# A change to a kernel

A Trainium2 kernel in raw Bass. Each change is traced through the code before it is run; then its result is given, and at the end why.

## The inputs

From the reference program:

~~~python
kernel_name = 'mk_macaron_d4_jaxref_r8_22bfd1'
~~~

The reference program's inputs, by name, type and shape:

~~~text
L0_attn_x: float32 [4, 1024, 128]
L0_attn_qkv_w: float32 [128, 384]
L0_attn_qkv_b: float32 [384]
L0_attn_out_w: float32 [128, 128]
L0_attn_out_b: float32 [128]
L0_attn_g_attn: float32 [128]
L0_attn_b_attn: float32 [128]
L0_attn_g1: float32 [128]
L0_attn_b1: float32 [128]
L0_attn_g2: float32 [128]
L0_attn_b2: float32 [128]
L0_attn_w_ctx: float32 [128, 128]
L0_attn_w_x: float32 [128, 128]
L0_attn_b_inl: float32 [128]
L0_attn_ff_w1: float32 [128, 512]
L0_attn_ff_b1: float32 [512]
L0_attn_ff_w2: float32 [512, 128]
L0_attn_ff_b2: float32 [128]
L0_ffn_w_gate: float32 [352, 128]
L0_ffn_w_up: float32 [352, 128]
L0_ffn_w_down: float32 [128, 352]
L1_attn_W_qkv: float32 [128, 384]
L1_attn_b_qkv: float32 [384]
L1_attn_W_out: float32 [128, 128]
L1_attn_b_out: float32 [128]
L1_ffn_gate_w: float32 [8, 128]
L1_ffn_gate_up_proj: float32 [8, 1024, 128]
L1_ffn_down_proj: float32 [8, 128, 512]
L2_attn_W_qkv: float32 [128, 384]
L2_attn_W_out: float32 [128, 128]
L2_ffn_shared_w1: float32 [512, 128]
L2_ffn_shared_w2: float32 [128, 512]
L2_ffn_experts_w1: float32 [8, 512, 128]
L2_ffn_experts_w2: float32 [8, 128, 512]
L2_ffn_gate_w: float32 [8, 128]
L3_attn_Wq: float32 [128, 128]
L3_attn_Wk: float32 [128, 128]
L3_attn_Wv: float32 [128, 128]
L3_attn_Wo: float32 [128, 128]
L3_ffn_w1_w: float32 [512, 128]
L3_ffn_w1_s: float32 [512]
L3_ffn_w2_w: float32 [512, 128]
L3_ffn_w2_s: float32 [512]
L3_ffn_h1_w: float32 [512, 512]
L3_ffn_h1_s: float32 [512]
L3_ffn_h2_w: float32 [512, 512]
L3_ffn_h2_s: float32 [512]
L3_ffn_w3_w: float32 [128, 512]
L3_ffn_w3_s: float32 [128]
~~~

## The kernel

This version passes the check below. Parts that the changes do not touch are left out, as marked.

~~~python
import collections
import itertools
from contextlib import ExitStack, contextmanager
import numpy as np
import concourse.bass as bass
from concourse import mybir
F32 = mybir.dt.float32
BF16 = mybir.dt.bfloat16
U32 = mybir.dt.uint32
F32R = mybir.dt.float32r
ALU = mybir.AluOpType
ACT = mybir.ActivationFunctionType
AX = mybir.AxisListType
P = 128
BATCH, SEQ = 4, 1024
TILES = BATCH * SEQ // P
CT = 4
CW = CT * P
# ... lines 19 to 27 left out
    def sem(self, name):
        s = self.counters.enter_context(self.nc.semaphore(f"{self.name}_{name}"))
        self.sems.append(s)
        return s
# ... lines 32 to 47 left out
        for before in USED:
# ... lines 49 to 52 left out
        self.eng, self.sem, self.at = eng, sem, 0
    def start(self, value):
        self.base, self.at = value, 0
# ... lines 56 to 65 left out
def tile_of(t, i, n=1):
    return t[:, bass.ds(i, n), :]
def upper(v, dst, src):
    return v.tensor_copy(dst.bitcast(F32R), src)
def lower(eng, dst, src, up):
    return eng.tensor_tensor(dst.bitcast(F32R), src, up, ALU.subtract)
def product(pe, out, lhs, rhs, start=True, stop=True):
    for k, (i, j) in enumerate(((0, 0), (0, 1), (1, 0))):
        mm = pe.matmul(out, lhs[i].bitcast(F32R), rhs[j].bitcast(F32R), start=start and k == 0, stop=stop and k == 2)
# ... lines 75 to 113 left out
class Front:
# ... lines 115 to 150 left out
        p.tensor_tensor(self.rstd[:, u, :], self.ve[:, u, :], self.g.mhalf[:, 0:CT], ALU.pow).then_inc(self.s_rstd, 1)
    def normalise(self, v, c, u, signal=True):
        if c == 0 and self.head:
            v.sem_inc(self.s_xn, 1)
            return
        v.wait_ge(self.s_rstd, c + 1)
        v.wait_ge(self.s_turned, c + 1)
        for k in range(CT):
            last = v.tensor_scalar(self.xn[:, u, k, :], flat(tile_of(self.g.x, c * CT + k)), self.mv[:, u, k, 0:1],
                                   self.rstd[:, u, k:k + 1], ALU.subtract, ALU.mult)
        if signal:
            last.then_inc(self.s_xn, 1)
        return last
    def turn(self, pe, c, u, source=None):
        pe.wait_ge(self.s_xn, c + 1)
        pe.wait_ge(self.s_copied, c + 1)
        for k in range(CT):
            last = pe.transpose(self.psT[:, k * P:(k + 1) * P], (source[:, u] if source else self.tiles(c))[:, k, :], self.g.ident[:])
        last.then_inc(self.s_turned, 1)
    def copy(self, a, c, u, scale=1.0, bias=0.0):
        a.wait_ge(self.s_turned, c + 3)
        a.activation(self.xT[:, u, :], self.psT[:], ACT.Identity, bias=bias, scale=scale).then_inc(self.s_copied, 1)
    def ready(self, pe, c):
        pe.wait_ge(self.s_copied, c + 2)
TOPK, EXPERTS = 2, 8
GT = 8
GROUPS_T = TILES // GT
SLOTS = TILES * TOPK + EXPERTS - 1
PAIRED = TILES * TOPK
# ... lines 180 to 185 stand in the diff
        self.table = sb("route_table", [P, sum(widths)])
        ends = list(itertools.accumulate(widths))
        self.before, self.slot, self.trash, self.steps, self.lower, self.lane, self.inside, self.token = (
            self.table[:, e - w:e] for e, w in zip(ends, widths))
        self.lower = self.lower.rearrange("p (a b) -> p a b", b=8)
        self.beforeb = sb("before_bf16", [P, P], BF16)
        self.laneb = sb("lane_bf16", [P, P], BF16)
        self.slotb = sb("slot_bf16", [P, SLOTS], BF16)
        self.ones = sb("ones_bf16", [P, P], BF16)
def sparse_stage(nc, g, name, parts, w_all, w_down, gate_w, gated, lines, room, xrows, ys, loaded, prefetch=None, ahead=0):
    st = Stage(nc, name)
    took = taken_head(g)
    head = Head(st, g, ahead) if ahead else None
    r = g.routes
    shared = not gated
    halves = 2 if gated else 1
    T, E = TILES, EXPERTS
    W = E * HID
# ... lines 204 to 211 stand in the diff
    lanes = room[:, 2048:2048 + GT * P].bitcast(BF16).rearrange("p (u k n) -> p u k n", u=2, k=GT)
    cells = room[:, 3072:3072 + GT * 2 * SLOTS].bitcast(BF16).rearrange("p (u k n) -> p u k n", u=2, k=GT)
    left = room[:, 4208 + YB * P:]
    def scratch(name, *shape):
        nonlocal left
        n = int(np.prod(shape))
        if left.shape[1] < n:
            return st.sb(name, [P, *shape])[:]
        taken, left = left[:, 0:n], left[:, n:]
        dims = "abc"[:len(shape)]
        return taken.rearrange(f"p ({' '.join(dims)}) -> p {' '.join(dims)}", **dict(zip(dims, shape)))
    XT = CHUNKS if shared else 2
    xT = st.sb("xT", [P, XT, CW])[:] if shared else h
    stats = st.sb("ln_stats", [P, GROUPS_T, GT, 6])
    mv = st.sb("ln_mv", [P, GROUPS_T, GT, 2])
    ve = st.sb("ln_ve", [P, GROUPS_T, GT])
    rstd = st.sb("ln_rstd", [P, GROUPS_T, GT])
    t1, t2, ones, oq = scratch("t1", T, E), scratch("t2", T, E), scratch("ones", TOPK, T, E), scratch("oq", TOPK, T, E)
    count, inc, over, step = scratch("count", E, T), scratch("inc", E, T), scratch("over", E, T), scratch("step", SLOTS, 7)
    tops = st.sb("tops", [P, TOPK, T])
    pick = st.sb("pick", [P, T])
    diff = st.sb("diff", [P, T])
    fall = st.sb("fall", [P, T])
    share = st.sb("share", [P, T])
    weight = st.sb("weight", [P, TOPK, T])
    tot = st.sb("tot", [P, E], BF16)
    tiles_e = st.sb("tiles_e", [P, E])
    tri = st.sb("tri", [P, E, E])
    prev = st.sb("prev", [P, E])
# ... lines 241 to 244 left out
    f1, f2, f3, f4 = (st.sb(f"f{i}", [P, SLOTS]) for i in range(4))
    rowi = st.sb("row_index", [P, SLOTS], U32)
    dest = st.sb("dest_index", [P, SLOTS], U32)
    woff = st.sb("woff", [P, SLOTS], U32)
    x_hi, x_lo = st.sb("x_hi", [P, 2, P]), st.sb("x_lo", [P, 2, P])
    h_all = st.sb("h_all", [P, 2, CW]) if shared else None
    bank = [st.ps(f"bank{i}") for i in range(8)]
    ps_g, ps_p, ps_t, ps_l = bank[0], bank[3], bank[4:6], bank[6]
    ps_d = [bank[1 + c % 2 if c < 4 else 1] for c in range(CHUNKS)]
    A, B, psH = (bank[0:2], (bank[2], bank[7]), bank[4:6]) if gated else (bank[4:6], None, bank[6:8])
    psX, psY = bank[3], bank[6] if gated else bank[2]
    (s_stats, s_mv, s_ve, s_rstd, s_xn, s_stored, s_turned, s_copied, s_logits, s_chain, s_fall, s_tot, s_cells, s_table,
     s_wl) = (st.sem(n) for n in (
        "stats", "mv", "ve", "rstd", "xn", "stored", "turned", "copied", "logits", "chain", "fall", "tot", "cells", "table",
        "w_loaded"))
    s_sup, s_sh, s_sdn, s_sadd = (st.sem(n) for n in ("sh_up", "sh_h", "sh_down", "sh_added"))
    s_xt, s_xhi, s_xlo, s_gate, s_up, s_silu, s_h, s_ht, s_hc, s_down, s_y = (
        st.sem(n) for n in ("x_turned", "x_hi", "x_lo", "gate", "up", "silu", "h", "h_turned", "h_copied", "down", "y"))
# ... lines 263 to 267 left out
    s_row, s_sc = g.s_row[R], g.s_scattered
    rows0 = [g.sparse_runs % 2 * 16 * len(range(i, SLOTS, R)) for i in range(R)]
    outs0 = [g.sparse_runs * 16 * len(range(i, SLOTS, YB)) for i in range(YB)]
# ... lines 271 to 279 left out
    with st.block() as block:
        @block.sync
        def _(sp):
# ... lines 283 to 292 left out
            for i in range(YB):
                sp.wait_ge(s_sc[i], outs0[i] + 16 * len(range(i, SLOTS, YB)))
# ... lines 295 to 300 left out
                    sp.dma_start(both[:, c % 4, rank], src[:, rank]).then_inc(s_yl[c % 4], 16)
        @block.gpsimd
        def _(p):
            def power(i):
                if i == 0 and took:
                    p.sem_inc(s_ve, 1)
                    p.sem_inc(s_rstd, 1)
                    return
                p.wait_ge(s_mv, i + 1)
                p.tensor_tensor(ve[:, i, :], mv[:, i, :, 1], g.eps[:], ALU.add).then_inc(s_ve, 1)
                p.wait_ge(s_ve, i + 1)
                p.tensor_tensor(rstd[:, i, :], ve[:, i, :], g.mhalf[:], ALU.pow).then_inc(s_rstd, 1)
            for i in range(GROUPS_T):
                power(i)
            p.wait_ge(s_chain, DIFF)
            p.tensor_tensor(fall[:], g.inv_e[:, 0:1].to_broadcast([P, T]), diff[:], ALU.pow).then_inc(s_fall, 1)
            p.wait_ge(s_chain, PLACED)
            for n in range(GROUPS_T * TOPK):
                if n >= 2:
                    p.wait_ge(s_table, n - 1)
                for k in OTHERS:
                    j = n * GT + k
                    last = p.tensor_scalar(lanes[:, n % 2, k, :], r.laneb[:], lo[:, j:j + 1], None, ALU.is_equal)
                last.then_inc(s_aside, 1)
            def gather(s):
                if s >= R:
                    p.wait_ge(s_xt, s - R + 1)
                p.indirect_dma_start(xr[:, s % R, :], None, xrows, bass.IndirectOffsetOnAxis(ap=rowi[:, s:s + 1], axis=0)).then_inc(s_row[s % R], 16)
            def scatter(s):
                p.wait_ge(s_y, s + 1)
# ... lines 331 to 343 stand in the diff
        @block.tensor
        def _(pe):
            def turn(c):
                pe.wait_ge(s_xn, c + 1)
                if c >= 2:
                    pe.wait_ge(s_copied, c - 1)
                for k in range(CT):
                    mm = pe.transpose(ps_t[c % 2][:, k * P:(k + 1) * P], group(c // 2)[:, c % 2 * CT + k, :], g.ident[:])
                mm.then_inc(s_turned, 1)
            def logits(c):
                pe.wait_ge(s_copied, c + 1)
                for k in range(CT):
                    at = (c * CT + k) * E
                    mm = pe.matmul(ps_l[:, at:at + E], xT[:, c % XT, k * P:(k + 1) * P], gate_w,
                                   start=(c == 0 and k == 0), stop=(k == CT - 1), skip_group_check=True)
                mm.then_inc(s_logits, 1)
            units = iter(range(UNITS))
            def all_down(i):
                c, j = i // 4, i % 4
                pe.wait_ge(s_sh, i + 1)
                if j == 0 and c >= 2:
                    pe.wait_ge(s_sadd, c - 1 if c <= 4 else c)
                for k in range(CT):
                    mm = pe.matmul(ps_d[c][:, k * P:(k + 1) * P], h_all[:, i % 2, k * P:(k + 1) * P],
                                   w_down[:, E * HID + j * P:E * HID + (j + 1) * P], start=(j == 0 and k == 0),
                                   stop=(j == 3 and k == CT - 1), skip_group_check=True)
                mm.then_inc(s_sdn, 1)
            def always(n):
                for i in itertools.islice(units, n):
# ... lines 373 to 375 left out
                    pe.matmul(ps_g[:], w_all[:, j * P:(j + 1) * P], xT[:, c, :], start=True, stop=True).then_inc(s_sup, 1)
                    if i and i != BEFORE:
                        all_down(i - 1)
                    if i == UNITS - 1:
                        all_down(i)
            for sem, n in loaded:
                pe.wait_ge(sem, n)
            turn(0)
            for c in range(CHUNKS):
                if c + 1 < CHUNKS:
                    turn(c + 1)
                logits(c)
                if c in EARLY:
                    always(1)
            always(CHOOSING)
            pe.wait_ge(s_chain, TOTAL)
            pe.matmul(ps_p[:, 0:E], r.beforeb[:], tot[:], start=True, stop=True)
            pe.matmul(ps_p[:, E:2 * E], r.ones[:], tot[:], start=True, stop=True).then_inc(s_tot, 1)
            always(PLACING)
            for n in range(GROUPS_T * TOPK):
                pe.wait_ge(s_aside, n + 1)
                pe.wait_ge(s_cells, n + 1)
                for k in range(GT):
                    mm = pe.matmul(ps_p[:, 2 * E:2 * E + 2 * SLOTS], lanes[:, n % 2, k, :], cells[:, n % 2, k, :],
                                   start=(n == 0 and k == 0), stop=(n == GROUPS_T * TOPK - 1 and k == GT - 1), skip_group_check=True)
                mm.then_inc(s_table, 1)
                if n + 1 < GROUPS_T * TOPK:
                    always(ASIDE)
            if shared:
# ... lines 405 to 416 stand in the diff
                for half, out in ((0, A), (1, B))[:halves]:
                    mm = product(pe, out[s % 2][:], (x_hi[:, s % 2, :], x_lo[:, s % 2, :]),
                                 [t[:, half * W:(half + 1) * W][:, bass.ds(at[s], HID)] for t in (up_hi, up_lo)])
                    mm.then_inc(s_up if half == halves - 1 else s_gate, 1)
            def turn_h(s):
                pe.wait_ge(s_h, s + 1)
                if s >= 2:
                    pe.wait_ge(s_hc, s - 1)
                for j in range(4):
                    mm = pe.transpose(psH[s % 2][:, j * P:(j + 1) * P], h[:, s % 2, j * P:(j + 1) * P], g.ident[:])
# ... lines 427 to 446 stand in the diff
                if s >= 2:
                    down(s - 2)
        @block.scalar
        def _(a):
            units = iter(range(UNITS))
            def copy(c):
                a.wait_ge(s_turned, c + 1)
                if c >= XT:
                    a.wait_ge(s_logits, c - XT + 1)
                a.activation(xT[:, c % XT, :], ps_t[c % 2][:], ACT.Identity).then_inc(s_copied, 1)
            def always(n):
                for i in itertools.islice(units, n):
                    a.wait_ge(s_sup, i + 1)
                    if i >= 2:
                        a.wait_ge(s_sdn, i - 1)
                    a.activation(h_all[:, i % 2, :], ps_g[:], ACT.Silu).then_inc(s_sh, 1)
            for c in range(CHUNKS):
                copy(c)
                if c - 1 in EARLY:
                    always(1)
            always(BEFORE - len(EARLY))
            def active(s):
                if gated:
                    a.wait_ge(s_gate, s + 1)
                    if s >= 2:
                        a.wait_ge(s_h, s - 1)
                    a.activation(silu[:, s % 2, :], A[s % 2][:], ACT.Silu).then_inc(s_silu, 1)
                else:
                    a.wait_ge(s_up, s + 1)
                    if s >= 2:
                        a.wait_ge(s_ht, s - 1)
                    a.activation(h[:, s % 2, :], A[s % 2][:], ACT.Silu).then_inc(s_h, 1)
            def copy_h(s):
                a.wait_ge(s_ht, s + 1)
                if s >= 2:
                    a.wait_ge(s_down, s - 1)
                a.activation(hT[:, s % 2, :], psH[s % 2][:], ACT.Identity).then_inc(s_hc, 1)
            def take_y(s):
# ... lines 485 to 491 stand in the diff
                if gated and 1 <= s <= SLOTS:
                    copy_h(s - 1)
                always(1)
                if s >= 2:
                    take_y(s - 2)
            a.wait_ge(s_chain, WEIGHTS)
            for c in range(CHUNKS):
                a.wait_ge(s_yl[c % 4], 16 * TOPK * (c // 4 + 1))
                for k in range(CT):
                    yk = both[:, c % 4, 1, k, :]
                    last = a.activation(yk, yk, ACT.Identity, scale=weight[:, 1, c * CT + k:c * CT + k + 1])
                last.then_inc(s_scaled, 1)
        @block.vector
        def _(v):
            link = Chain(v, s_chain)
            wide = [P, T, E]
            falling = g.falling[:, 0:E].unsqueeze(1).to_broadcast(wide)
            logit = ps_l[:, 0:T * E].rearrange("p (t e) -> p t e", e=E)
            def statistics(i):
                if i == 0 and took:
                    v.sem_inc(s_stats, 1)
                    v.sem_inc(s_mv, 1)
                    return
                for k in range(GT):
                    last = v.bn_stats(stats[:, i, k, :], flat(tile_of(g.x, i * GT + k)))
                last.then_inc(s_stats, 1)
                v.wait_ge(s_stats, i + 1)
                for k in range(GT):
                    last = v.bn_aggr(mv[:, i, k, :], stats[:, i, k, :])
# ... lines 521 to 563 left out
            link.then(v.tensor_tensor(tri[:], r.lower, tiles_e[:].unsqueeze(1).to_broadcast([P, E, E]), ALU.mult))
# ... lines 565 to 574 left out
            for n in range(GROUPS_T * TOPK):
                if n >= 2:
                    v.wait_ge(s_table, n - 1)
                for k in range(GT):
                    j = n * GT + k
                    if k not in OTHERS:
                        v.tensor_scalar(lanes[:, n % 2, k, :], r.laneb[:], lo[:, j:j + 1], None, ALU.is_equal)
                    last = v.tensor_scalar(cells[:, n % 2, k, 0:SLOTS], r.slotb[:], hi[:, j:j + 1], float(j + 1), ALU.is_equal, ALU.mult)
                last.then_inc(s_first, 1)
                v.wait_ge(s_first, n + 1)
                v.tensor_scalar(cells[:, n % 2, :, SLOTS:2 * SLOTS], cells[:, n % 2, :, 0:SLOTS], 0.0, r.token, ALU.is_gt, ALU.mult).then_inc(s_cells, 1)
                if shared and n in (0, 3, 6):
                    add(n // 3)
            link.at = PLACED
            v.wait_ge(s_table, GROUPS_T * TOPK)
            mark, token = ps_p[:, 2 * E:2 * E + SLOTS], ps_p[:, 2 * E + SLOTS:2 * E + 2 * SLOTS]
            link.then(v.tensor_scalar(f1[:], mark, PAIRED / 2 + 0.5, -float(T), ALU.is_gt, ALU.mult))
            link.then(v.scalar_tensor_tensor(f2[:], token, float(T), f1[:], ALU.mult, ALU.add))
            link.then(v.tensor_tensor(f2[:], mark, f2[:], ALU.add))
            link.then(v.tensor_scalar(rowi[:], f2[:], -1.0, 0.0, ALU.add, ALU.max))
            assert link.at == ROWS
            link.then(v.scalar_tensor_tensor(f3[:], mark, 0.5, r.trash, ALU.is_lt, ALU.mult))
            link.then(v.scalar_tensor_tensor(f4[:], token, float(PAIRED), f3[:], ALU.mult, ALU.add))
            link.then(v.scalar_tensor_tensor(dest[:], mark, -1.0, f4[:], ALU.add, ALU.add))
            assert link.at == DEST
            if shared:
                add(3)
            link.then(v.tensor_tensor(step[:], r.slot.unsqueeze(2).to_broadcast([P, SLOTS, 7]),
                                      prev[:, 1:E].unsqueeze(1).to_broadcast([P, SLOTS, 7]), ALU.is_ge))
            link.then(v.tensor_reduce(f1[:], step[:], AX.X, ALU.add))
            link.then(v.tensor_scalar(woff[:], f1[:], float(HID), None, ALU.mult))
            assert link.at == WOFF
            def halve_x(s):
# ... lines 608 to 616 stand in the diff
                if s >= 2:
                    v.wait_ge(s_ht, s - 1)
                v.tensor_tensor(h[:, s % 2, :], silu[:, s % 2, :], B[s % 2][:], ALU.mult).then_inc(s_h, 1)
            def copy_h(s):
                v.wait_ge(s_ht, s + 1)
# ... lines 622 to 633 stand in the diff
                    add(3 + s // 4)
                if s == 20:
                    v.wait_ge(s_fall, 1)
                    link.then(v.tensor_scalar(share[:], fall[:], 1.0, None, ALU.add))
                    link.then(v.reciprocal(share[:], share[:]))
                    link.then(v.tensor_tensor(fall[:], fall[:], share[:], ALU.mult))
                    link.then(v.tensor_scalar(weight[:, 0, :], share[:], 0.5, None, ALU.mult))
                    link.then(v.tensor_scalar(weight[:, 1, :], fall[:], 0.5, None, ALU.mult))
            def weighted(c, rank):
                for k in range(CT):
                    t = c * CT + k
                    xt = flat(tile_of(g.x, t))
                    last = v.scalar_tensor_tensor(xt, both[:, c % 4, rank, k, :], weight[:, rank, t:t + 1], xt, ALU.mult, ALU.add)
                return last
            for c in range(CHUNKS + 1):
                if c < CHUNKS:
                    v.wait_ge(s_yl[c % 4], 16 * TOPK * (c // 4 + 1))
                    weighted(c, 0).then_inc(s_pair, 1)
                if c:
                    v.wait_ge(s_pair, c)
                    v.wait_ge(s_scaled, c)
                    xc = tile_of(g.x, (c - 1) * CT, CT)
                    v.tensor_tensor(xc, xc, both[:, (c - 1) % 4, 1], ALU.add).then_inc(s_sum, 1)
                if c == AT and head:
                    v.wait_ge(s_sum, 2)
                    head.statistics(v)
                if c == AT + 2 and head:
                    head.normalise(v)
def ffn3_stage(nc, g, name, w, parts, loaded, out=None, ahead=0):
# ... lines 663 to 673 left out
    x_hi, x_lo = st.sb("x_hi", [P, 2, CW]), st.sb("x_lo", [P, 2, CW])
# ... lines 675 to 681 left out
    s_up, s_silu, s_down, s_y, s_back, s_summed = (st.sem(n) for n in ("up", "silu", "down", "y", "back", "summed"))
# ... lines 683 to 685 left out
    s_xhi, s_xlo = (st.sem(n) for n in ("x_hi", "x_lo"))
# ... lines 687 to 689 left out
    with st.block() as block:
# ... lines 691 to 715 left out
        def _(pe):
# ... lines 717 to 720 left out
            def pair(c, u, j):
                if j == 0:
                    pe.wait_ge(s_xlo, c + 1)
# ... lines 724 to 726 left out
                x = (x_hi[:, u, :], x_lo[:, u, :])
# ... lines 728 to 745 left out
            def back(c):
                pe.wait_ge(s_y, c + 1)
                for t in range(CT):
                    mm = pe.transpose(ps_d[:, t * P:(t + 1) * P], yT[:, t * P:(t + 1) * P], g.ident[:])
# ... lines 750 to 773 left out
        def _(a):
# ... lines 775 to 790 left out
            def scaled(c):
                a.wait_ge(s_down, c + 1)
                a.activation(yT[:], ps_d[:], ACT.Copy, scale=scale[:, 4 * FT:4 * FT + 1]).then_inc(s_y, 1)
# ... lines 794 to 809 left out
        def _(v):
            v.sem_inc(s_summed, 1)
            v.sem_inc(s_h[0], 1)
            def halve_x(c, u):
                v.wait_ge(f.s_copied, c + 2)
                upper(v, x_hi[:, u, :], f.xT[:, u, :]).then_inc(s_xhi, 1)
                v.wait_ge(s_xhi, c + 1)
                lower(v, x_lo[:, u, :], f.xT[:, u, :], x_hi[:, u, :]).then_inc(s_xlo, 1)
            def halve(c, m, j):
                v.wait_ge(s_h[m], c * FT + j + 1 + (FT if m else 1))
                upper(v, h_hi[m][:, j, :], h[m][:, j, :]).then_inc(s_hi[m], 1)
                v.wait_ge(s_hi[m], c * FT + j + 1)
                lower(v, h_lo[m][:, j, :], h[m][:, j, :], h_hi[m][:, j, :]).then_inc(s_lo[m], 1)
# ... lines 823 to 832 left out
            halve_x(0, 0)
# ... lines 834 to 836 left out
            halve_x(1, 1)
# ... lines 838 to 843 left out
            def body(c, u, last):
# ... lines 845 to 861 left out
                if left(c) >= 2:
                    halve_x(c + 2, u)
# ... lines 864 to 887 left out
def linear_stage(nc, g, name, w, tables, q_scale, floor, loaded, ahead=0):
# ... lines 889 to 910 left out
        st.sem(n) for n in ("q_up", "k_up", "v_up", "kv_added", "num", "o_turned", "out_up"))
    s_qe, s_qr, s_v, s_ke, s_kr, s_oc = (st.sem(n) for n in ("q_exp", "q_relu", "v_copied", "k_exp", "k_relu", "o_copied"))
    s_ones, s_qp, s_qd, s_kp, s_kd, s_qf, s_kf, s_cut, s_den, s_o, s_x = (
        st.sem(n) for n in ("ones", "q_parts", "q_turned", "k_parts", "k_turned", "qf", "kf", "cut", "den", "o", "x"))
# ... lines 915 to 918 left out
    def turned(c):
# ... lines 920 to 922 left out
    with st.block() as block:
# ... lines 924 to 1026 left out
        def _(pe):
# ... lines 1028 to 1061 left out
            def turn_o(c):
# ... lines 1063 to 1065 left out
                for t in range(CT):
                    mm = pe.transpose(turned(c)[:, t * P:(t + 1) * P], o[:, c % 2, t * P:(t + 1) * P], g.ident[:])
# ... lines 1068 to 1124 left out
        def _(a):
# ... lines 1126 to 1150 left out
            def copy_o(c):
                a.wait_ge(s_ot, c + 1)
                a.activation(oT[:, c % 2, :], turned(c), ACT.Copy).then_inc(s_oc, 1)
# ... lines 1154 to 1236 left out
def start_stage(nc, g, d, w_up, w_down, s_first, s_x):
# ... lines 1238 to 1243 left out
    bank = [st.ps(f"bank{i}") for i in range(3)]
    s_raw, s_down, s_clear, s_vec, s_q, s_turned, s_copied, s_ident, s_set = (
        st.sem(n) for n in ("raw", "raw_down", "clear", "vec", "q", "turned", "copied", "ident", "set"))
# ... lines 1247 to 1249 left out
    with st.block() as block:
        @block.sync
        def _(sp):
# ... lines 1253 to 1258 left out
            sp.dma_start(g.ident[:], d["ident"]).then_inc(s_ident, 16)
# ... lines 1260 to 1267 left out
        def _(v):
# ... lines 1269 to 1298 left out
            v.tensor_copy(g.identb[:], g.ident[:]).then_inc(s_set, 1)
# ... lines 1300 to 1305 left out
        def _(pe):
            pe.wait_ge(s_ident, 16)
            pe.wait_ge(s_q, 1)
            for i, (_, _, rows, at) in enumerate(turns):
                if i >= 3:
                    pe.wait_ge(s_copied, i - 2)
                pe.transpose(bank[i % 3][:, 0:rows], q[0:rows, at:at + P], g.ident[0:rows, 0:rows]).then_inc(s_turned, 1)
            pe.wait_ge(s_q, 2)
            for k, (at, rows) in enumerate(FFN0_CUTS):
                pe.wait_ge(s_copied, 4 + k)
                pe.transpose(bank[k % 3][0:rows, 0:P], q[:, WIDE + at:WIDE + at + rows], g.ident[:]).then_inc(s_turned, 1)
        @block.scalar
        def _(a):
# ... lines 1319 to 1321 left out
            for k, (at, rows) in enumerate(FFN0_CUTS):
                a.wait_ge(s_turned, 7 + k)
                a.copy(w_down[0:rows, k, :], bank[k % 3][0:rows, 0:P]).then_inc(s_copied, 1)
def ffn0_stage(nc, g, name, w_up, w_down, prefetch=None, ahead=0):
# ... lines 1326 to 1334 left out
    hT = st.sb("hT", [P, 2, 3 * P])
# ... lines 1336 to 1339 left out
    s_up, s_silu, s_h, s_ht, s_hc, s_dt, s_down, s_sum, s_zero = (
        st.sem(n) for n in ("up", "silu", "h", "h_turned", "h_copied", "down_tile", "down", "summed", "zeroed"))
# ... lines 1342 to 1344 left out
    with st.block() as block:
# ... lines 1346 to 1475 left out
        def _(pe):
# ... lines 1477 to 1482 left out
            def up(c, t):
                if c > last:
                    return
                f.ready(pe, c)
                pe.wait_ge(s_h, c * CT + t + 1)
                lhs = f.xT[:, c % 2, t * P:(t + 1) * P]
                pe.matmul(ps_g[t % 2][:, 0:FFN0], lhs, w_up[:, 0:FFN0], start=True, stop=True)
                pe.matmul(ps_u[t % 2][:, 0:FFN0], lhs, w_up[:, FFN0:2 * FFN0], start=True, stop=True).then_inc(s_up, 1)
            def down(c, t):
# ... lines 1492 to 1494 left out
                for k, (_, rows) in enumerate(FFN0_CUTS):
                    mm = pe.matmul(ps_d[:, t * P:(t + 1) * P], hT[0:rows, t % 2, k * P:(k + 1) * P], w_down[0:rows, k, :],
                                   start=(t == 0 and k == 0), stop=(t == CT - 1 and k == 2), skip_group_check=True)
                mm.then_inc(s_down if t == CT - 1 else s_dt, 1)
            def finish(c):
                fh.wait_done(pe, c)
                for t in range(CT):
                    pe.wait_ge(s_hc, c * CT + t + 1)
                    for k in range(3):
                        mm = pe.transpose(ps_h[:, k * P:(k + 1) * P], hq[:, t, k * P:(k + 1) * P], g.ident[:])
# ... lines 1505 to 1509 left out
            up(0, 0)
            up(0, 1)
            turn(1)
            up(0, 2)
            up(0, 3)
            up(1, 0)
            up(1, 1)
            turn(2)
            for c in range(CHUNKS):
                up(c + 1, 2)
                up(c + 1, 3)
                up(c + 2, 0)
                up(c + 2, 1)
# ... lines 1523 to 1525 left out
        def _(a):
# ... lines 1527 to 1546 left out
            for c in range(CHUNKS):
# ... lines 1548 to 1551 left out
                for t in range(CT):
                    a.wait_ge(s_ht, c * CT + t + 3)
                    a.copy(hT[:, t % 2, :], ps_h[:, 0:3 * P]).then_inc(s_hc, 1)
# ... lines 1555 to 1557 left out
        self.sem, self.names, self.per = sem, names, len(names)
# ... lines 1559 to 1601 left out
GH = 4
GROUPS = HEADS // GH
AHEAD = 2
TPB = SEQ // P
def fetch_rows(eng, dst, src, side, n, sem):
    b, hq = divmod(n, GROUPS)
    at = 0
# ... lines 1609 to 1614 left out
def qkv_stage(nc, g, name, w, affine, q_parts, k_parts, q_sb, k_sb, values, loaded):
# ... lines 1616 to 1619 left out
    rest = st.sb("rest", [P, 2, 2, CW])
    parts = st.sb("parts", [P, 2, 2, 3, CW], BF16)
    bank = [st.ps(n) for n in ("ps_q", "ps_k")]
    ps_v = st.ps("ps_v")
    last = CHUNKS - 1
    s_up, s_first, s_rest, s_second, s_third = ([st.sem(f"{n}_{x}") for x in "qk"] for n in ("up", "first", "rest", "second", "third"))
    s_vup, s_vout, s_once = (st.sem(n) for n in ("v_up", "v_out", "once"))
    s_stored = [st.sem(f"stored{u}") for u in range(2)]
    s_blank, s_fetched = st.sem("blank"), st.sem("fetched")
    def piece(side, j):
        return 2 - j if side else j
    with st.block() as block:
# ... lines 1632 to 1670 left out
        def _(v):
# ... lines 1672 to 1708 left out
            for c in range(CHUNKS):
# ... lines 1710 to 1714 left out
                for side, b in enumerate(("bq", "bk")):
                    v.wait_ge(s_first[side], c + 1)
                    v.scalar_tensor_tensor(rest[:, u, side, :], bank[side][:], w[b], parts[:, u, side, piece(side, 0), :],
# ... lines 1718 to 1724 left out
                for side in range(2):
                    v.wait_ge(s_second[side], c + 1)
                    v.tensor_tensor(parts[:, u, side, piece(side, 2), :], rest[:, u, side, :], parts[:, u, side, piece(side, 1), :], ALU.subtract).then_inc(s_third[side], 1)
# ... lines 1728 to 1751 left out
        def _(a):
# ... lines 1753 to 1758 left out
            for c in range(CHUNKS):
# ... lines 1760 to 1762 left out
                for side, b in enumerate(("bq", "bk")):
                    a.wait_ge(s_up[side], c + 1)
                    a.activation(parts[:, u, side, piece(side, 0), :], bank[side][:], ACT.Identity, bias=w[b]).then_inc(s_first[side], 1)
                if c + 2 <= last:
                    f.copy(a, c + 2, u, gain, bias)
                for side in range(2):
                    a.wait_ge(s_rest[side], c + 1)
                    a.activation(parts[:, u, side, piece(side, 1), :], rest[:, u, side, :], ACT.Copy).then_inc(s_second[side], 1)
# ... lines 1771 to 1775 left out
def core_stage(nc, g, name, causal, q_parts, k_parts, m_dram, q_sb, k_sb, values, att, weights=()):
# ... lines 1777 to 1797 left out
    units = list(itertools.product(range(PAIRED), range(TPB)))
# ... lines 1799 to 1817 left out
    def order():
        firsts = {n: [("first", n, u, i) for u in range(len(units)) for i in range(len(tiles(n, u)))] for n in range(N)}
        todo = []
        for n in range(N):
            late = firsts[n + 1][:4] if n + 1 < N else []
            early = firsts[n][4:] if n else firsts[n]
            todo += [*early, ("rows", n, 0, 0), *late[:2], ("turn", n, 0, 0), *late[2:], ("split", n, 0, 0)]
# ... lines 1825 to 1870 left out
        for n in range(N):
            seconds = itertools.product(range(N2), range(2))
            steps_done, chunks_done = itertools.count(n * N2 - lag), itertools.count(2 * n - 1)
# ... lines 1874 to 1902 left out
    bank = {e: i % len(one) for i, e in enumerate(ring)}
    earlier = {e: ring[i - len(one)] if i >= len(one) else None for i, e in enumerate(ring)}
# ... lines 1905 to 1909 left out
    place = {e: i for i, e in enumerate(events)}
# ... lines 1911 to 1913 left out
    assert all(place["first", *b[1:3], 1] < place[a] for a, b in zip(diffs[2:], diffs))
    def fetched(n):
        return 16 * ((LOADS if n % GROUPS >= AHEAD else 0) + (LOADS + 2) * (n // GROUPS))
    (s_first, s_read, s_row, s_rowT, s_left, s_neg, s_mst, s_mld, s_filled, s_wide, s_weighed, s_moved, s_turned, s_normed, s_rec, s_vals,
     s_zero, s_low, s_knegs) = (
        st.sem(n) for n in ("first", "first_read", "row", "row_turned", "left", "neg", "m_stored", "m_loaded", "filled", "wide", "weighed", "moved",
                            "turned", "normed", "recip", "vals", "zero", "low", "k_neg"))
# ... lines 1921 to 1923 left out
    with st.block() as block:
# ... lines 1925 to 1954 left out
        def _(p):
            p.memset(vals[:], 0.0).then_inc(s_zero, 1)
            p.wait_ge(s_zero, 1)
            def turn_sign(n):
                hq = n % GROUPS
                if n >= AHEAD:
                    p.wait_ge(s_loaded[hq], fetched(n))
# ... lines 1962 to 2000 left out
        def _(pe):
# ... lines 2002 to 2018 left out
            for e, later in itertools.zip_longest(work, work[1:]):
                what, n, k, i = e
                hq = n % GROUPS
                if what == "first":
# ... lines 2023 to 2025 left out
                    if k == i == 0 and n >= AHEAD:
                        pe.wait_ge(s_loaded[hq], fetched(n))
# ... lines 2028 to 2031 left out
                elif what == "diff":
# ... lines 2033 to 2039 left out
                    if causal:
                        for part, side in itertools.product(range(2), both):
# ... lines 2042 to 2055 left out
                elif what == "turn":
                    wait_bank(e)
                    pe.wait_ge(s_row, n + 1)
                    pe.matmul(one[bank[e]][0:GH * TPB, 0:P], mrow[:], g.ident[:], start=True, stop=True).then_inc(s_rowT, 1)
                    last = None
                elif what == "second":
# ... lines 2062 to 2068 left out
                    if mask:
                        for part, side in itertools.product(range(2), both):
# ... lines 2071 to 2092 left out
                elif what == "out":
                    wait_bank(e)
                    pe.wait_ge(s_moved, 2 * n + k + 1)
                    for t in range(CT):
                        mm = pe.transpose(one[bank[e]][:, t * P:(t + 1) * P], oT[:, k, t * P:(t + 1) * P], g.ident[:])
# ... lines 2098 to 2121 left out
        def _(v):
            v.memset(mx[:], -3.0e38).then_inc(s_low, 1)
            v.wait_ge(s_low, 1)
            for e in events:
# ... lines 2126 to 2146 left out
                elif what == "split":
# ... lines 2148 to 2150 left out
                    turned = one[bank["turn", n, 0, 0]][0:GH * TPB, 0:P]
                    v.tensor_scalar(nm[:, 0, :], turned, -1.0, None, ALU.mult).then_inc(s_neg, 1)
                    v.wait_ge(s_neg, n * 3 + 1)
                    v.scalar_tensor_tensor(left[:], turned, -1.0, nm[:, 0, :], ALU.mult, ALU.subtract).then_inc(s_left, 1)
# ... lines 2155 to 2166 left out
def project_stage(nc, g, name, att, w_out, b_out, prefetch=None):
# ... lines 2168 to 2173 left out
    s_taken, s_turned, s_copied, s_up, s_y, s_summed = (st.sem(n) for n in ("taken", "turned", "copied", "up", "y", "summed"))
    with st.block() as block:
# ... lines 2176 to 2182 left out
        def _(pe):
            pe.sem_inc(s_turned, 2)
            def turn(c, u):
                pe.wait_ge(s_taken, c + 1)
                pe.wait_ge(s_copied, c + 1)
                for t in range(CT):
                    mm = pe.transpose(ps_t[u][:, t * P:(t + 1) * P], taken[:, u, t, :], g.ident[:])
# ... lines 2190 to 2211 left out
        def _(v):
            v.sem_inc(s_summed, 2)
            def body(c, u, last):
                v.wait_ge(s_up, c + 3)
                v.tensor_tensor(y[:, u], ps_o[u][:].rearrange("p (t n) -> p t n", n=P), b_out.unsqueeze(1).to_broadcast([P, CT, P]),
                                ALU.add).then_inc(s_y, 1)
                v.wait_ge(s_y, c + 1)
# ... lines 2219 to 2221 left out
def finish0_stage(nc, g, name, att, w, ahead=0):
# ... lines 2223 to 2225 left out
    S, D, E, F = ([st.ps(f"{n}{a}") for a in range(2)] for n in "SDEF")
    z = st.sb("z", [P, 3, 2, CT, P])
    zn, zh = st.sb("zn", [P, 2, CT, P]), st.sb("zh", [P, 2, CT, P])
    aT, cT, first, qT, uT, hT = (st.sb(n, [P, 2, CW]) for n in ("aT", "cT", "t_first", "qT", "uT", "hT"))
# ... lines 2230 to 2236 left out
        st.sem(n) for n in ("set", "marked", "turn_att", "c_up", "ctx_up", "out_up", "turn_z", "u_up", "turn_s", "turn_h", "f1", "f2"))
    (s_at, s_ct, s_cc, s_so, s_t0, s_tanh, s_seed, s_ht, s_sf, s_gelu) = (
        st.sem(n) for n in ("aT", "cT", "ctx", "out_seed", "t_first", "tanh", "seed", "hT", "ff_seed", "gelu"))
    (s_z, s_z2, s_zn, s_t, s_q, s_z3, s_hn, s_y, s_x) = (
        st.sem(n) for n in ("z", "z2", "zn", "t", "q", "z3", "hn", "y", "x"))
# ... lines 2242 to 2259 left out
    with st.block() as block:
# ... lines 2261 to 2275 left out
        def _(pe):
            def turn_att(n):
                for a in two:
                    if n:
                        pe.wait_ge(s_t0, at(n - 1, a))
                    for t in range(CT):
                        mm = pe.transpose(F[a][:, t * P:(t + 1) * P], att[:, (n * 2 + a) * CT + t, :], g.ident[:])
# ... lines 2283 to 2298 left out
            def turn_z(n):
                for a in two:
                    pe.wait_ge(s_zn, at(n, a))
                    pe.wait_ge(s_z2, at(n, a))
                    for t in range(CT):
                        mm = pe.transpose(F[a][:, t * P:(t + 1) * P], zn[:, a, t, :], g.ident[:])
# ... lines 2305 to 2309 left out
            def turn_s(p):
                for a in two:
# ... lines 2312 to 2314 left out
                    for t in range(CT):
                        mm = pe.transpose(D[a][:, t * P:(t + 1) * P], state(ITERS, a)[:, t * P:(t + 1) * P], g.ident[:])
                    mm.then_inc(s_ts, 1)
            def turn_h(p):
                for a in two:
                    pe.wait_ge(s_hn, at(p, a))
                    pe.wait_ge(s_z3, at(p, a))
                    for t in range(CT):
                        mm = pe.transpose(D[a][:, t * P:(t + 1) * P], zh[:, a, t, :], g.ident[:])
                    mm.then_inc(s_th, 1)
            def feed(p, a):
                for j in range(FT):
# ... lines 2327 to 2330 left out
                    pe.matmul(D[j % 2][:], w["ff1"][:, j * P:(j + 1) * P], hT[:, a, :], start=True, stop=True).then_inc(s_f1, 1)
# ... lines 2332 to 2375 left out
        def _(s):
# ... lines 2377 to 2380 left out
            def copy_c(n):
                for a in two:
                    s.wait_ge(s_c, at(n, a))
                    s.activation(cT[:, a, :], F[a][:], ACT.Identity, bias=w["b_out_col"]).then_inc(s_ct, 1)
            def keep(n):
                for a in two:
                    s.wait_ge(s_cx, at(n, a))
                    s.activation(ctx[:, n % 2, a, :], F[a][:], ACT.Identity, bias=w["b_inl"]).then_inc(s_cc, 1)
# ... lines 2389 to 2391 left out
            def start(n):
                for a in two:
                    s.wait_ge(s_tz, at(n, a))
                    s.activation(first[:, a, :], F[a][:], ACT.Identity, bias=b1[:], scale=g1[:]).then_inc(s_t0, 1)
# ... lines 2396 to 2406 left out
            def copy_h(p):
                for a in two:
                    s.wait_ge(s_th, at(p, a))
                    s.activation(hT[:, a, :], D[a][:], ACT.Identity, bias=w["b2"], scale=w["g2"]).then_inc(s_ht, 1)
                for a in two:
                    if p:
                        s.wait_ge(s_y, at(p - 1, a))
# ... lines 2414 to 2445 left out
        def _(v):
# ... lines 2447 to 2489 left out
            def finish(p, a):
                zz = z[:, p % 3, a]
                v.wait_ge(s_f2, at(p, a))
                v.tensor_tensor(zz, cut(E[a][:]), zz, ALU.add).then_inc(s_y, 1)
                v.wait_ge(s_y, at(p, a))
# ... lines 2495 to 2530 left out
def build(nc, d, out):
    g = Globals()
    with ExitStack() as stack:
        def sb(name, shape, dt=F32):
            return stack.enter_context(nc.sbuf_tensor(name, shape, dt))
        def sem(name):
            return stack.enter_context(nc.semaphore(name))
        g.x = sb("x", [P, TILES, P])
        g.head, g.head_turn = None, 0
        g.head_mv, g.head_ve, g.head_rstd = sb("head_mv", [P, 2, GT, 2]), sb("head_ve", [P, 2, GT]), sb("head_rstd", [P, 2, GT])
        g.head_xn = [sb("head_xn0", [P, GT, P])[:], sb("head_xn1", [P, CT, P])[:]]
        g.ident = sb("ident", [P, P])
        g.mhalf = sb("minus_half", [P, 8])
        g.eps = sb("eps", [P, 8])
        g.inv_e = sb("inverse_e", [P, 8])
        g.blocks = sb("blocks", [P, P])
        g.identb = sb("ident_bf16", [P, P], BF16)
        g.steps = sb("steps", [P, 6, P], BF16)
        g.behind = sb("behind", [P, CW])
        g.falling = sb("falling", [P, CT * 8])
        g.routes = Routes(sb)
        g.ar1 = sb("arena1", [P, 12800])
        until_layer3 = stack.enter_context(ExitStack())
        g.ar2 = until_layer3.enter_context(nc.sbuf_tensor("arena2", [P, 9224], F32))
        loaded = {}
        def loads(sp, layer, pairs):
            s = loaded[layer][0]
            for dst, src in pairs:
                sp.dma_start(dst, src).then_inc(s, 16)
            loaded[layer][1] += 16 * len(pairs)
        for layer in ("a0", "l1", "l2", "a2", "l3"):
# ... lines 2562 to 2568 stand in the diff
        expert_lines = g.ar2[:, 0:4096]
        w1_down = g.ar1[:, 8192:12288]
        w1_gate = g.ar1[:, 12288:12296]
        pairs1 = [(g.ar1[:, 8192:12288], d["m1_down"]), (w1_gate, d["m1_gate"])]
        w2_down = g.ar2[:, 4608:9216]
        w2_room = g.ar1[:, 0:6400]
        w2_gate = g.ar2[:, 9216:9224]
        w2_all = g.ar2[:, 4096:4608]
        pairs2 = [(g.ar2[:, 4608:9216], d["m2_down"]), (w2_gate, d["m2_gate"]), (w2_all, d["m2_up"][:, 8 * HID:9 * HID])]
        o3 = {}
        at = 6400
        pairs3 = []
        for n in ("f3_scale", "a3_qkv", "a3_out"):
            w = d[n].shape[1]
            o3[n] = g.ar1[:, at:at + w]
            pairs3.append((o3[n], d[n]))
            at += w
        assert at <= 12800
        o3["room"] = g.ar1[:, 0:6400]
        def parts(n, width):
            return [nc.dram_tensor(f"{n}_{half}", (P, width), F32).ap() for half in ("hi", "lo")]
        f3 = [(n, d[n].shape[1]) for n in ("f3_w1", "f3_w2", "f3_h1", "f3_h2", "f3_w3")]
        F3 = sum(w for _, w in f3)
        m1_parts, m2_parts, f3_parts = parts("m1", d["m1_up"].shape[1]), parts("m2", d["m2_up"].shape[1]), parts("f3", F3)
        weights = []
        for names, to in ((["m1_up"], m1_parts), (["m2_up"], m2_parts), ([n for n, _ in f3], f3_parts)):
            done = 0
            for n in names:
                for c in range(0, d[n].shape[1], CUT):
                    w = min(CUT, d[n].shape[1] - c)
# ... lines 2599 to 2633 left out
        ys = nc.dram_tensor("expert_out", (YROWS + SLOTS * P, P), F32).ap()
# ... lines 2635 to 2660 left out
    at = np.arange(half)
# ... lines 2662 to 2676 left out
def layout(i):
    c = np.ascontiguousarray
    d = {"x": i["L0_attn_x"]}
    d["ident"] = np.eye(P, dtype=np.float32)
    token = np.arange(P, dtype=np.float32)
    slot = np.arange(SLOTS, dtype=np.float32)
# ... lines 2683 to 2688 left out
    d["m1_up"] = i["L1_ffn_gate_up_proj"].transpose(2, 0, 1).reshape(P, 8, 2, HID).transpose(0, 2, 1, 3).reshape(P, -1)
# ... lines 2690 to 2714 left out
    d["f0_gate"], d["f0_up"], d["f0_down"] = (i[f"L0_ffn_w_{n}"] for n in ("gate", "up", "down"))
# ... lines 2716 to 2745 left out
~~~

## The check

Each version is built for the chip and then run in the instruction-level simulator with its race detector on. The run must end, and the outputs must be finite and agree with the reference within bounds. A version can fail by a data race, a semaphore race, a deadlock, NaN or inf, wrong values, a read of memory that it has not written, or a refusal by the build. The simulator fills memory that was never written with NaN and refuses most reads of bytes that still belong to an earlier tile.

## Change 1, to the kernel above

~~~diff
--- before.py
+++ after.py
@@ -180,6 +180,13 @@
 YROWS = P * PAIRED
 HID = 512
 ROUND = 1.5 * 2.0 ** 23
+def gathers_behind(s, gated):
+    if gated:
+        return min(SLOTS, 8 + s + 1)
+    early = 16
+    if s < early:
+        return min(12 + 2 * (s + 1), s + 24)
+    return min(SLOTS, early + 23 + (s - early + 1) * 4 // 7)
 class Routes:
     def __init__(self, sb):
         widths = (P, SLOTS, SLOTS, TILES, 64, P, EXPERTS * TILES, 1)
@@ -204,8 +211,8 @@
     up_hi, up_lo = (st.sb(f"up_{n}", [P, halves * W]) for n in ("hi", "lo"))
     xn = lines[:, 0:T * P].rearrange("p (t n) -> p t n", n=P)
     both = lines[:, 0:4 * TOPK * CW].rearrange("p (c r k n) -> p c r k n", c=4, r=TOPK, k=CT)
-    R, YB = (8, 4) if gated else (24, 4)
-    FIRST, MORE = (8, 1) if gated else (6, 2)
+    R, YB = (8, 8) if gated else (24, 8)
+    fetched = [gathers_behind(s, gated) for s in range(-1, SLOTS)]
     xr = room[:, 0:R * P].rearrange("p (r n) -> p r n", n=P) if gated else st.sb("xr", [P, R, P])[:]
     h, hT, silu = (room[:, at:at + 2 * CW].rearrange("p (u n) -> p u n", u=2) for at in (1024, 2048, 3072))
     y = room[:, 4208:4208 + YB * P].rearrange("p (u n) -> p u n", n=P)
@@ -331,13 +338,12 @@
                 p.indirect_dma_start(ys, bass.IndirectOffsetOnAxis(ap=dest[:, s:s + 1], axis=0), y[:, s % YB, :], None).then_inc(s_sc[s % YB], 16)
             p.wait_ge(s_stored, 16 * GROUPS_T)
             p.wait_ge(s_chain, ROWS)
-            rest = iter(range(FIRST, SLOTS))
-            for s in range(FIRST):
+            for s in range(fetched[0]):
                 gather(s)
             p.wait_ge(s_chain, DEST)
             for s in range(SLOTS):
                 scatter(s)
-                for n in itertools.islice(rest, min(MORE, max(0, s + R + 1 - min(FIRST + MORE * s, s + R)))):
+                for n in range(fetched[s], fetched[s + 1]):
                     gather(n)
             if head:
                 head.power(p)
@@ -405,12 +411,13 @@
                 all_down(BEFORE - 1)
             def turn_x(s):
                 pe.wait_ge(s_row[s % R], rows0[s % R] + 16 * (s // R + 1))
-                if s:
-                    pe.wait_ge(s_xlo, s)
-                pe.transpose(psX[:, 0:P], xr[:, s % R, :], g.ident[:]).then_inc(s_xt, 1)
+                if s >= 2:
+                    pe.wait_ge(s_xlo, s - 1)
+                pe.transpose(psX[:, s % 2 * P:(s % 2 + 1) * P], xr[:, s % R, :], g.ident[:]).then_inc(s_xt, 1)
             at = {}
+            def place(s):
+                at[s] = pe.value_load(woff[0:1, s:s + 1], min_val=0, max_val=7 * HID)
             def up(s):
-                at[s] = pe.value_load(woff[0:1, s:s + 1], min_val=0, max_val=7 * HID)
                 pe.wait_ge(s_xlo, s + 1)
                 if s >= 2:
                     pe.wait_ge(s_h, s - 1)
@@ -427,20 +434,24 @@
                 mm.then_inc(s_ht, 1)
             def down(s):
                 pe.wait_ge(s_hc, s + 1)
-                if s:
-                    pe.wait_ge(s_y, s)
+                if s >= 2:
+                    pe.wait_ge(s_y, s - 1)
                 for j in range(4):
-                    mm = pe.matmul(psY[:, 0:P], hT[:, s % 2, j * P:(j + 1) * P], w_down[:, j * P:][:, bass.ds(at[s], P)],
+                    mm = pe.matmul(psY[:, s % 2 * P:(s % 2 + 1) * P], hT[:, s % 2, j * P:(j + 1) * P], w_down[:, j * P:][:, bass.ds(at[s], P)],
                                    start=(j == 0), stop=(j == 3))
                 mm.then_inc(s_down, 1)
             pe.wait_ge(s_chain, WOFF)
             pe.wait_ge(s_wl, 32 * halves)
-            turn_x(0)
+            place(0)
+            for s in range(2):
+                turn_x(s)
             for s in range(SLOTS + 2):
-                if s + 1 < SLOTS:
-                    turn_x(s + 1)
                 if s < SLOTS:
                     up(s)
+                if s + 2 < SLOTS:
+                    turn_x(s + 2)
+                if s + 1 < SLOTS:
+                    place(s + 1)
                 if 1 <= s <= SLOTS:
                     turn_h(s - 1)
                 always(1)
@@ -485,7 +496,7 @@
                 a.wait_ge(s_down, s + 1)
                 if s >= YB:
                     a.wait_ge(s_sc[s % YB], outs0[s % YB] + 16 * (s // YB))
-                a.activation(y[:, s % YB, :], psY[:, 0:P], ACT.Identity).then_inc(s_y, 1)
+                a.activation(y[:, s % YB, :], psY[:, s % 2 * P:(s % 2 + 1) * P], ACT.Identity).then_inc(s_y, 1)
             for s in range(SLOTS + 2):
                 if s < SLOTS:
                     active(s)
@@ -608,9 +619,10 @@
                 v.wait_ge(s_xt, s + 1)
                 if s >= 2:
                     v.wait_ge(s_up, s - 1)
-                upper(v, x_hi[:, s % 2, :], psX[:, 0:P]).then_inc(s_xhi, 1)
+                turned = psX[:, s % 2 * P:(s % 2 + 1) * P]
+                upper(v, x_hi[:, s % 2, :], turned).then_inc(s_xhi, 1)
                 v.wait_ge(s_xhi, s + 1)
-                lower(v, x_lo[:, s % 2, :], psX[:, 0:P], x_hi[:, s % 2, :]).then_inc(s_xlo, 1)
+                lower(v, x_lo[:, s % 2, :], turned, x_hi[:, s % 2, :]).then_inc(s_xlo, 1)
             def multiply(s):
                 v.wait_ge(s_silu, s + 1)
                 v.wait_ge(s_up, s + 1)
@@ -622,12 +634,13 @@
                 if s >= 2:
                     v.wait_ge(s_down, s - 1)
                 v.tensor_copy(hT[:, s % 2, :], psH[s % 2][:]).then_inc(s_hc, 1)
-            halve_x(0)
+            for s in range(2):
+                halve_x(s)
             for s in range(SLOTS + 1):
-                if s + 1 < SLOTS:
-                    halve_x(s + 1)
                 if gated and s < SLOTS:
                     multiply(s)
+                if s + 2 < SLOTS:
+                    halve_x(s + 2)
                 if not gated and s >= 1:
                     copy_h(s - 1)
                 if shared and s in (4, 8, 12, 16):
@@ -2562,7 +2575,7 @@
             loaded[layer] = [sem(f"loaded_{layer}"), 0]
         s_first, s_x = sem("loaded_first"), sem("loaded_x")
         g.s_row = {n: [sem(f"row{n}_{i}") for i in range(n)] for n in (8, 24)}
-        g.s_scattered = [sem(f"scattered{i}") for i in range(4)]
+        g.s_scattered = [sem(f"scattered{i}") for i in range(8)]
         g.s_wraw, g.s_wput = ([sem(f"w_{n}{i}") for i in range(2)] for n in ("raw", "put"))
         g.sparse_runs = 0
         w1_room = g.ar1[:, 0:8192]
~~~

### Trace

1. The diff, hunk by hunk.
 - `gathers_behind(s, gated)`: a new count of gathers allowed after scatter s.
 - `YB` goes from 4 to 8 in both stages; `FIRST, MORE` are replaced by the list `fetched`. This touches `y`, `left`, `outs0`.
 - Pool queue: the gather loops follow `fetched`.
 - `turn_x`: two halves of `psX` (bank 3), with the `s_xlo` wait one slot looser. `value_load` moves to `place`.
 - `down`: two halves of `psY`, with the `s_y` wait one slot looser. The PE loop runs `turn_x` two slots ahead.
 - `take_y` and `halve_x` read by halves. The Vector loop runs `halve_x` two ahead, after `multiply`.
 - `g.s_scattered` has 8 semaphores.

2. Constants. `TILES` = 4*1024/128 = 32, so `SLOTS = TILES * TOPK + EXPERTS - 1` = 64 + 7 = 71. The room layout agrees: `cells` starts at 3072 and takes 8*2*71 = 1136 words, ending at 4208, where `y` begins.

3. Does `y` still fit? `y` is 8*128 = 1024 words, 4208 to 5232. The gated room is `g.ar1[:, 0:8192]` and the ungated room 6400 words, so both hold it. In the ungated stage `left` drops from 1680 to 1168 words. t1, t2 and ones take 1024, so oq (512) falls back to `st.sb`, about 2 KiB more per partition; `count` (256) already exceeded the 144 words left before. The SBUF total cannot be formed from the printed lines, and the growth is small.

4. `s_scattered` with YB = 8. Both stages use 8, so `outs0[i]` = runs * 16 * len(range(i, 71, 8)) matches the increments on `s_sc[s % YB]`. `take_y(8)` waits for `outs0[0] + 16`, which scatter(0) gives. The sync wait uses the same formula. The index stays in range and the counts close.

5. `place` and `at`. `place(0)` follows the `WOFF` wait. Iteration s reads `at[s]` in `up(s)` and places s+1 afterwards; `down(s - 2)` reads an older entry. Every key exists before use.

6. `psX` bytes. `turn_x(2)` rewrites half 0 after `s_xlo` >= 1, which `lower` of slot 0 raises after both Vector reads. For general s the wait `s - 1` means slots 0 to s-2 were halved, so the same half is protected. `x_hi[s % 2]` is guarded by `s_up` >= s-1. Bytes are ordered.

7. Same bank, different halves. `turn_x(1)` has no wait on `s_xlo`, so PE may write columns 128 to 255 of bank 3 while Vector reads columns 0 to 127. `psY` has the same shape: `down(1)` may write while ScalarE reads half 0. The Trainium skill's PSUM page states that TensorE and another engine on the same bank and quadrant at once raise a collision, even at disjoint columns. The old waits `s_xlo >= s` and `s_y >= s` kept these apart. This is a possible conflict of bank, not of bytes; whether the simulator's detector works by bank is not shown by the code.

8. Is the new PE order live on its own? Gated: iteration s has `up(s)`, `turn_x(s + 2)`, then `down(s - 2)`. `up(2)` needs `s_h` >= 1, from `multiply(0)`, which needs only `up(0)` and silu. `halve_x(2)` needs `turn_x(2)`, queued before `up(2)`. No cycle among PE, ScalarE and Vector.

9. Gathers in the gated stage. `fetched[0]` = 8; after scatter(s) the count is 8+s+1, up to 71. gather(8+s) waits `s_xt` >= s+1. Before `down(s)` in iteration s+2, PE issues `turn_x(s + 4)`, which needs gather s+4 to have been issued before scatter(s) waits on `s_y`. The count then is 8+s, at least s+5. This stage is live, and gather 70 is issued after scatter(62).

10. Gathers in the ungated stage, first trips. `fetched[0]` = min(12, 23) = 12. After scatter(0) the count is 14, after scatter(11) it is min(36, 35) = 35, after scatter(15) it is 39. The requirement of s+5 before scatter(s) is met: at s = 0, 12 against 5; at s = 16, 39 against 21. gather(n) waits `s_xt` >= n-23: after scatter(15), n reaches 38 and needs 15 turns, already done.

11. Last trip. `min(SLOTS, early + 23 + (s - early + 1) * 4 // 7)` at s = 70 is 39 + 220//7 = 39 + 31 = 70. `range(fetched[70], fetched[71])` therefore ends at gather 69. gather(70) is never issued, although the old iterator reached `SLOTS`. `turn_x(70)` waits on `s_row[22]` for `rows0[22] + 16 * 3`; only slots 22 and 46 supply increments, two of three. Lines that might set `rows0` relative to earlier runs are partly left out, but the requirement still counts three gathers from this stage.

12. Is there a stall sooner? With s = 59, before scatter(59) the count is `gathers_behind(58)` = 39 + 43*4//7 = 39 + 24 = 63, so gathers 0 to 62 are out. gather(63) needs count 64, and `gathers_behind(59)` = 39 + 176//7 = 64: it is issued only after scatter(59). scatter(59) waits `s_y` >= 60, from `take_y(59)`, which waits `s_down` >= 60, from `down(59)`. That sits in PE iteration 61, after `turn_x(63)`, which waits for gather(63) on `s_row[15]`. PE waits for Pool, Pool for ScalarE, ScalarE for PE: a closed cycle. One slot before, s = 58: the count is 39 + 168//7 = 63 against the needed 63, so it still runs. Slot 59 is the first block.

13. Could anything else issue gather(63)? The only calls to `gather` in the printed Pool code are the `fetched[0]` loop and the loop after `scatter(s)`. Neither issues gather(63) ahead of scatter(59). The cycle stands on any schedule.

14. Weighing. The ungated gather pacing gives a certain cycle at slot 59, with a missing last gather behind it. The shared banks of `psX` and `psY` are a possible earlier conflict, dependent on timing and on a bank-level detector. The certain fault ranks first: the forecast is a hang in the ungated sparse stage.

Verdict before the run: it deadlocks (chance of passing: 4 in 100).

### Result

The version failed with a data race.

~~~text
PsumBankConflict: PSUM bank conflict (core 0): PE WRITE(moe1_first_bank3) and the earlier DVE READ(moe1_first_bank3) both use PSUM bank 3, partitions 0-31, and nothing orders them: the earlier instruction is DVE instruction #2784 and engine PE is only synchronized with DVE instructions through #2783.
Prior Instruction I-21691 : DVE TensorCopy wait:S[moe1_first_x_turned]>=1 out=[dt.float32r@moe1_first_x_hi_set:[[256, 128], [1, 128]]] in=[dt.float32@moe1_first_bank3_set:[[512, 128], [1, 128]]]  update:S[moe1_first_x_hi]++1
Current Instruction I-15770 :  PE Matmult wait:S[row8_1]>=16 out=[dt.float32@moe1_first_bank3_set+128:[[512, 128], [1, 128]]] in=[dt.float32@ident_set:[[128, 128], [1, 128]], dt.float32@arena1_set+128:[[12800, 128], [1, 128]]] start_tensor_calc=True stop_tensor_calc=True is_transpose=True tile_size=(128, 128) tile_position=(0, 0)  update:S[moe1_first_x_turned]++1
~~~

## Trying a fix

Step 7: PE writes moe1_first_bank3+128 synchronized only through DVE #2783, while #2784 reads that bank. No bank is spare, so turn_x must await s_xlo >= s; down's psY wait has the same slip. Steps 11 and 12 show the ungated pacing deadlock, mended with a floor of s + 9.

~~~diff
--- before.py
+++ after.py
@@ -187,5 +187,5 @@
     if s < early:
         return min(12 + 2 * (s + 1), s + 24)
-    return min(SLOTS, early + 23 + (s - early + 1) * 4 // 7)
+    return min(SLOTS, max(8 + s + 1, early + 23 + (s - early + 1) * 4 // 7))
 class Routes:
     def __init__(self, sb):
@@ -412,6 +412,6 @@
             def turn_x(s):
                 pe.wait_ge(s_row[s % R], rows0[s % R] + 16 * (s // R + 1))
-                if s >= 2:
-                    pe.wait_ge(s_xlo, s - 1)
+                if s:
+                    pe.wait_ge(s_xlo, s)
                 pe.transpose(psX[:, s % 2 * P:(s % 2 + 1) * P], xr[:, s % R, :], g.ident[:]).then_inc(s_xt, 1)
             at = {}
@@ -435,6 +435,6 @@
             def down(s):
                 pe.wait_ge(s_hc, s + 1)
-                if s >= 2:
-                    pe.wait_ge(s_y, s - 1)
+                if s:
+                    pe.wait_ge(s_y, s)
                 for j in range(4):
                     mm = pe.matmul(psY[:, s % 2 * P:(s % 2 + 1) * P], hT[:, s % 2, j * P:(j + 1) * P], w_down[:, j * P:][:, bass.ds(at[s], P)],
~~~

Each write of psX or psY now follows every earlier read of its bank, and each read follows its own write. turn_x(s + 2) needs only halve_x(s + 1), which Vector queues before multiply(s), so no new cycle forms. The floor supplies s + 9 gathers where s + 6 are needed and reaches 71. What remains is a hidden fault in left-out lines or in the wider y ring. Chance of passing: 88 in 100.

The patched version passed the check.

The run confirms the patched version as a whole; it was not run on a chip. The `s_xlo` and `s_y` waits cure the bank conflicts by order and add none beyond that. They give up the overlap of writing one half while the other is read, so the halves of `psX` and `psY` no longer serve a purpose; the wider `y` ring and the new queue order stay. The `s_y` wait and the gather floor were not tested alone.

## Why change 1 failed

The Trainium skill's PSUM page gives the deciding rule: engines must be ordered by bank and quadrant, not by address. It measured collisions at disjoint columns as a hardware error with wrong data, so a run on the chip would be exposed to that error whenever the accesses overlap. Before the change, `pe.wait_ge(s_xlo, s)` and `pe.wait_ge(s_y, s)` gave that order.

For the pacing the rule is that every gather PE needs ahead of `down(s)` must be issued before scatter(s), and the count must end at `SLOTS`.

The trace in hindsight. Step 7 found the very pair but called it only "a possible conflict of bank", doubting that the detector works by bank. Missing order is enough: no lucky timing excuses `turn_x(1)`. Step 14 therefore ranked wrongly.

It also left out stage order. `R` = 8 belongs to the gated stage. The layer 1 weights are reshaped with `8, 2, HID`, which is gated, while layer 2 loads a ninth expert, the shared one. So the gated stage comes first, at slot 1, long before slot 59 of the ungated one.

The hang of steps 11 to 13 recounts correctly, but no run shows it. The patched version lacks it: before scatter(59) the count is max(67, 63) = 67 where 64 are needed, and it reaches 71 after scatter(62).

To carry over. When a PSUM buffer is split into halves of one bank and a wait is loosened to match, check that every pair of engines on that bank and quadrant is still ordered. Rank such an unordered pair by the stage and slot where it first occurs, not by how likely the overlap seems.
